# Moving the k_ba placement from GpSimd to ScalarE, with a semaphore for each placed tensor, and reordering row sums and the Z update in the GpSimd pair loop

A Trainium2 kernel in raw Bass, reviewed for correctness before it was run.

## The reference

~~~python
import numpy as np
import jax
import jax.numpy as jnp
def _softmax(x, axis=-1):
    return jax.nn.softmax(x, axis=axis)
def _gelu(x):
    return jax.nn.gelu(x, approximate=True)
def _silu(x):
    return jax.nn.silu(x)
def _sigmoid(x):
    return jax.nn.sigmoid(x)
def _layernorm(x, axis=-1, eps=1e-05):
    m = jnp.mean(x, axis=axis, keepdims=True)
    v = jnp.var(x, axis=axis, keepdims=True)
    return (x - m) / jnp.sqrt(v + eps)
def _scatter_add(tgt, idx, src, axis=0):
    return tgt.at[idx].add(src)
def _segment_sum(src, seg, n):
    return jax.ops.segment_sum(src, seg, n)
kernel_name = 'mk_adj_preln_d1_adj_r2_a1190a'
def setup_inputs(seed: int=0):
    np.random.seed(seed)
    _w = jnp.asarray
    def _rec_inputs():
        import jax
        import jax.numpy as jnp
        _gk = jax.random.key(seed)
        x = -0.0005207 + 1.001 * jax.random.normal(jax.random.fold_in(_gk, 1), (4096, 128), jnp.float32)
        _a = jax.random.bernoulli(jax.random.fold_in(_gk, 2), 0.00195312, (4096, 4096))
        _a = jnp.logical_or(_a, jnp.eye(4096, dtype=bool))
        _af = _a.astype(jnp.float32)
        _af = _af * jax.random.uniform(jax.random.fold_in(_gk, 3), (4096, 4096), jnp.float32, 0.05, 1)
        adj = _af
        return (x, adj)
    x, adj = _rec_inputs()
    def _L0_gnn_setup():
        import jax, jax.numpy as jnp
        import numpy as np
        D_IN = 128
        D_ATTN = 64
        STEPS = 2
        TOP_P = 0.9
        TAU = 1.0
        LN_EPS = 1e-05
        N_NODES = 4096
        def _top_p_attention(X, W1, W2, W3):
            q = X @ W1.T @ W2.T
            k = X @ W3.T
            logits = q @ k.T / TAU
            probs = jax.nn.softmax(logits, axis=-1)
            idx = jnp.argsort(-probs, axis=-1)
            sp = jnp.take_along_axis(probs, idx, axis=-1)
            cs = jnp.cumsum(sp, axis=-1)
            keep_sorted = cs - sp < TOP_P
            rows = jnp.arange(probs.shape[0])[:, None]
            mask = jnp.zeros(probs.shape, dtype=bool).at[rows, idx].set(keep_sorted)
            A = probs * mask
            return A / jnp.maximum(A.sum(-1, keepdims=True), 1e-12)
        key = jax.random.key(seed)
        ks = jax.random.split(key, 8)
        N, d, da, steps = (N_NODES, D_IN, D_ATTN, STEPS)
        X = jax.random.normal(ks[0], (N, d), dtype=jnp.float32)
        S = jax.random.uniform(ks[1], (N, N), dtype=jnp.float32)
        W1 = jax.random.normal(ks[2], (da, d), dtype=jnp.float32) / np.sqrt(d)
        W2 = jax.random.normal(ks[3], (da, da), dtype=jnp.float32) / np.sqrt(da)
        W3 = jax.random.normal(ks[4], (da, d), dtype=jnp.float32) / np.sqrt(d)
        U1 = jax.random.normal(ks[5], (steps, d, d), dtype=jnp.float32) / np.sqrt(d)
        U2 = jax.random.normal(ks[6], (steps, d, d), dtype=jnp.float32) / np.sqrt(d)
        ln_g = jnp.ones((d,), dtype=jnp.float32)
        ln_b = jnp.zeros((d,), dtype=jnp.float32)
        return {'X': X, 'S': S, 'W1': W1, 'W2': W2, 'W3': W3, 'U1': U1, 'U2': U2, 'ln_g': ln_g, 'ln_b': ln_b}
    _L0_gnn_all = _L0_gnn_setup()
    _L0_gnn_in = {k: v for k, v in _L0_gnn_all.items() if k in ('W1', 'W2', 'W3', 'U1', 'U2', 'ln_g', 'ln_b')}
    del _L0_gnn_all
    return {'x': x, 'adj': adj, 'L0_gnn_W1': _L0_gnn_in['W1'], 'L0_gnn_W2': _L0_gnn_in['W2'], 'L0_gnn_W3': _L0_gnn_in['W3'], 'L0_gnn_U1': _L0_gnn_in['U1'], 'L0_gnn_U2': _L0_gnn_in['U2'], 'L0_gnn_ln_g': _L0_gnn_in['ln_g'], 'L0_gnn_ln_b': _L0_gnn_in['ln_b']}
def reference(x, adj, L0_gnn_W1, L0_gnn_W2, L0_gnn_W3, L0_gnn_U1, L0_gnn_U2, L0_gnn_ln_g, L0_gnn_ln_b):
    import jax
    import jax.numpy as jnp
    def _L0_gnn_ref(X, S, W1, W2, W3, U1, U2, ln_g, ln_b):
        import jax, jax.numpy as jnp
        import numpy as np
        D_IN = 128
        D_ATTN = 64
        STEPS = 2
        TOP_P = 0.9
        TAU = 1.0
        LN_EPS = 1e-05
        N_NODES = 4096
        def _top_p_attention(X, W1, W2, W3):
            q = X @ W1.T @ W2.T
            k = X @ W3.T
            logits = q @ k.T / TAU
            probs = jax.nn.softmax(logits, axis=-1)
            idx = jnp.argsort(-probs, axis=-1)
            sp = jnp.take_along_axis(probs, idx, axis=-1)
            cs = jnp.cumsum(sp, axis=-1)
            keep_sorted = cs - sp < TOP_P
            rows = jnp.arange(probs.shape[0])[:, None]
            mask = jnp.zeros(probs.shape, dtype=bool).at[rows, idx].set(keep_sorted)
            A = probs * mask
            return A / jnp.maximum(A.sum(-1, keepdims=True), 1e-12)
        N = X.shape[0]
        R = S + jnp.eye(N, dtype=X.dtype)
        R = R / R.sum(-1, keepdims=True)
        Z = jnp.zeros_like(X)
        Xf = X
        Xa = X
        for n in range(STEPS):
            A = _top_p_attention(Xa, W1, W2, W3)
            Xf = R @ Xf
            Xa = A @ Xa
            Z = Z + Xf @ U1[n].T + Xa @ U2[n].T
        h = X + Z
        mu = h.mean(-1, keepdims=True)
        var = jnp.mean((h - mu) ** 2, axis=-1, keepdims=True)
        return (h - mu) / jnp.sqrt(var + LN_EPS) * ln_g + ln_b
    h = jnp.maximum(_layernorm(x, axis=-1), 0.0)
    x = x + _L0_gnn_ref(h, adj, L0_gnn_W1, L0_gnn_W2, L0_gnn_W3, L0_gnn_U1, L0_gnn_U2, L0_gnn_ln_g, L0_gnn_ln_b)
    return x
_drawn_inputs = setup_inputs
def setup_inputs(seed=0):
    import zlib
    import numpy as np
    out = dict(_drawn_inputs(seed))
    spreads = {'L0_gnn_ln_g': (1.0, 0.2), 'L0_gnn_ln_b': (0.0, 0.1)}
    factors = {}
    for name, (base, spread) in spreads.items():
        noise = np.random.default_rng([zlib.crc32(name.encode()), seed]).standard_normal(out[name].shape)
        drawn = base * np.exp(spread * noise) if base else spread * noise
        out[name] = jnp.asarray(drawn.astype(out[name].dtype))
    for name, factor in factors.items():
        out[name] = (out[name] * factor).astype(out[name].dtype)
    return out
~~~

## The kernel before

This version passed the check below.

Parts that the change does not touch are left out, as marked.

~~~python
import math
from contextlib import ExitStack
import concourse.bass as bass
from concourse import mybir
F32 = mybir.dt.float32
BF16 = mybir.dt.bfloat16
I32 = mybir.dt.int32
U8 = mybir.dt.uint8
ALU = mybir.AluOpType
ACT = mybir.ActivationFunctionType
AX = mybir.AxisListType
P = 128
STEPS = 2
TOP_P = 0.9
LN_EPS = 1e-5
BANK = 512
BISECTIONS = 42
ROUND = 4e-6
EVALS = (1, 2)
GUESS = ((-14.8658, -0.6017, -0.04, -0.0704, 1.6025),
         (-12.0063, -0.1983, 0.487, -0.7893, 1.3023))
SAMPLE = 1024
AHEAD = 18.0
AHEAD_AGAIN = 14.0
SHRINK = 10.0
FEW = 30.0
PIECES = 16
ROUNDS = 6
def program(nc, x, adj_t, w1, w2_t, w3_t, u1_t, u2_t, ln_g, ln_b, eye, out):
    N, D = x.shape
    DA = w1.shape[0]
    NT = N // P
    LN2 = math.log(2.0)
    LOG_NODES = math.log(N / math.sqrt(2 * math.pi))
    PAIRS = NT // 2
    CHUNK = 2 * BANK
    NC = N // CHUNK
    NB = N // BANK
    JC = 4
    AB = 4
    AC = NT // JC
    FILLS = NB + (PAIRS - 1) * (2 * NB + 2) + NB + 2
    xa_dram = nc.dram_tensor("xa_next", [N, D], F32, kind="Internal").ap()
    xf_dram = nc.dram_tensor("xf_next", [N, D], F32, kind="Internal").ap()
    z_dram = nc.dram_tensor("z_sum", [N, D], F32, kind="Internal").ap()
    def tiled(ap):
        return ap.rearrange("(t p) d -> p t d", p=P)
    with ExitStack() as ctx:
        def sb(name, shape, dt=F32):
            return ctx.enter_context(nc.sbuf_tensor(name, shape, dt))
        def sem(name):
            return ctx.enter_context(nc.semaphore(name))
        ps_logits = ctx.enter_context(nc.psum_tensor("ps_logits", [P, 2, CHUNK], F32))
        ps_turn = ctx.enter_context(nc.psum_tensor("ps_turn", [P, 2, BANK], F32))
        ps_att = ctx.enter_context(nc.psum_tensor("ps_att", [P, BANK], F32))
        ps_adj = ctx.enter_context(nc.psum_tensor("ps_adj", [P, BANK], F32))
# ... lines 57 to 63 left out
        k_ab = sb("k_ab", [P, N], BF16)
        k_ba = sb("k_ba", [P, N], BF16)
        k_ca = sb("k_ca", [P, N], BF16)
        adj_buf = sb("adj_buf", [P, AB, JC, 2 * P])
        row_acc = sb("row_acc", [P, 4, 2 * P])
# ... lines 69 to 76 left out
        zeros = sb("zeros", [P, 1])
        wq2 = sb("wq2", [D, 2, DA])
        wk2 = sb("wk2", [D, 2, DA])
        u_eye = sb("u_eye", [D, 2, 2 * D])
        u_last = sb("u_last", [D, 2, D])
# ... lines 82 to 88 left out
        unused = sb("unused", [P, N], U8)
        w1_sb = below[0:DA, 0:D]
        w2t_sb = below[0:DA, D:D + DA]
        gain = below[:, 0:D]
        shift = below[:, D:2 * D]
        small = sb("small", [P, 8 * PIECES])
        window = sb("window", [P, 8 * ROUNDS])
        window_sum = sb("window_sum", [P, 8 * ROUNDS])
        window_tmp = sb("window_tmp", [P, 8 * ROUNDS])
        bad = sb("bad", [P, 32])
        bad_t = sb("bad_t", [P, 32])
        bad_any = sb("bad_any", [P, 8])
        raw = sb("raw", [P, 2, 4])
        mass_of = sb("mass_of", [P, 2])
        expo = sb("expo", [P, 2, 4])
        point = sb("point", [P, 2, 4])
        top_of = sb("top_of", [P, 2])
        g = sb("g", [P, 2, 20])
        row_tmp = sb("row_tmp", [P, 2])
        row_sum = sb("row_sum", [P, 2])
        minus_one = sb("minus_one", [P, 1])
        halves = sb("halves", [P, 1])
        def build_tile(tile, tiles=2):
            return probs_t[:, tile:tile + tiles, :].rearrange("p a b -> p (a b)")
        x_t = [build_tile(2 * i) for i in range(2)]
        rest = [[build_tile(4 + 4 * i + 2 * w) for w in range(2)] for i in range(2)]
        part = [[[build_tile(12 + 6 * i + 3 * w + m, 1).bitcast(BF16) for m in range(3)] for w in range(2)]
                for i in range(2)]
        loaded_x = sem("loaded_x")
        loaded_w = sem("loaded_w")
        normed = sem("normed")
        squared = sem("squared")
        consts = sem("consts")
        wq_ready = sem("wq_ready")
        w_ready = sem("w_ready")
        xt_ready = sem("xt_ready")
        xt_copied = sem("xt_copied")
        qk_ready = sem("qk_ready")
        part1_ready = sem("part1_ready")
        part1_sub = sem("part1_sub")
        qk_split = sem("qk_split")
        part3_ready = sem("part3_ready")
        k_placed = sem("k_placed")
        logits_ready = sem("logits_ready")
        logits_taken = sem("logits_taken")
        max_ready = sem("max_ready")
        exp_ready = sem("exp_ready")
        masked = sem("masked")
        stats_ready = sem("stats_ready")
        guess_ready = sem("guess_ready")
        point_ready = sem("point_ready")
        density_ready = sem("density_ready")
        nodes_ready = sem("nodes_ready")
        eval_ready = sem("eval_ready")
        turn_full = sem("turn_full")
        turn_free = sem("turn_free")
        att_done = sem("att_done")
        att_copied = sem("att_copied")
        adj_done = sem("adj_done")
        adj_copied = sem("adj_copied")
        adj_loaded = [sem(f"adj_loaded{c}") for c in range(AB)]
        adj_used = sem("adj_used")
        adj_summed = sem("adj_summed")
        rows_done = sem("rows_done")
        rows_copied = sem("rows_copied")
        row_inv_ready = sem("row_inv_ready")
        x_pair_ready = sem("x_pair_ready")
        fin_ready = sem("fin_ready")
        z_ready = sem("z_ready")
        z_base_loaded = sem("z_base_loaded")
        stored = sem("stored")
        step_loaded = sem("step_loaded")
        step_done = sem("step_done")
        dve_seq = sem("dve_seq")
        pool_seq = sem("pool_seq")
        final_loaded = sem("final_loaded")
        final_stat = sem("final_stat")
        final_ready = sem("final_ready")
        out_stored = sem("out_stored")
        block = ctx.enter_context(nc.Block())
        def fill_base(step, p):
            return FILLS * step + NB + (p - 1) * (2 * NB + 2)
        def pairs(eng, body):
            body(0)
# ... lines 173 to 185 left out
        STORES = 3
# ... lines 187 to 189 left out
        def _(sp):
# ... lines 191 to 196 left out
            for b, u_t in enumerate((u2_t, u1_t)):
                sp.dma_start(u_eye[:, b, 0:D], u_t[0]).then_inc(loaded_w, 16)
                sp.dma_start(u_eye[:, b, D:2 * D], eye).then_inc(loaded_w, 16)
                sp.dma_start(u_last[:, b, :], u_t[1]).then_inc(loaded_w, 16)
            def load_adj(step, p, chunks=range(AC)):
                sp.to_reg(p * (2 * P) * 4)
                n = AC * (PAIRS * step + p)
                for c in chunks:
                    src = adj_t[c * JC * P:(c + 1) * JC * P, bass.ts(p, 2 * P)].rearrange("(j q) i -> q j i", q=P)
                    if not (step == 0 and is_first(p) and c < AB):
# ... lines 207 to 209 left out
                        elif is_first(p):
                            sp.wait_ge(adj_summed, AC * PAIRS)
                    sp.dma_start(adj_buf[:, c % AB], src).then_inc(adj_loaded[c % AB], 16)
            def rows(ap, p):
# ... lines 214 to 226 left out
            for step in range(STEPS):
                def body(p):
                    if step == 1 and not is_first(p):
                        load_base(p - 1)
                    load_adj(step, p, range(AB, AC))
                    if not is_first(p):
                        store(step, p - 1)
# ... lines 234 to 257 left out
        def _(pe):
            pe.wait_ge(loaded_w, 16 * 11)
            for half in range(2):
                mm = pe.matmul(ps_att[:, half * DA:(half + 1) * DA], w1_sb, w2t_sb, start=True, stop=True)
            mm.then_inc(wq_ready, 1)
            def build_qk(step):
                for g in range(NB):
                    n = NB * step + g
                    if step == 0 and g == 0:
                        pe.wait_ge(normed, 1)
# ... lines 268 to 272 left out
                    if g > 0:
                        product(n - 1)
                product(NB * step + NB - 1)
            def turn_x(step, g):
                n = NB * step + g
                if n >= 2:
                    pe.wait_ge(xt_copied, n - 1)
                for j in range(BANK // P):
                    mm = pe.transpose(ps_turn[:, g % 2, j * P:(j + 1) * P], xa[:, 4 * g + j, :], eye_sb[:])
                mm.then_inc(xt_ready, 1)
            def product(n):
# ... lines 284 to 286 left out
                for w, weight in enumerate((wq2, wk2)):
                    mm = pe.matmul(ps_logits[:, n % 2, w * BANK:(w + 1) * BANK], weight[:].rearrange("p a b -> p (a b)"),
                                   x_t[n % 2], start=True, stop=True)
                mm.then_inc(qk_ready, 1)
            def logits_of(step, t, chunks=range(NC)):
                for c in chunks:
# ... lines 293 to 295 left out
                    for b in range(2):
                        dst = ps_logits[:, c % 2, b * BANK:(b + 1) * BANK]
                        cols = slice((2 * c + b) * BANK, (2 * c + b + 1) * BANK)
                        for m, (q, k) in enumerate(((q_ab, k_ab), (q_ab, k_ba), (q_ac, k_ca))):
                            mm = pe.matmul(dst, q[:, bass.ts(t, P)], k[:, cols], start=(m == 0), stop=(m == 2))
                    mm.then_inc(logits_ready, 1)
            def turn(step, t, par, base):
                pe.wait_ge(masked, NT * step + t + 1)
                for f in range(NB):
                    if not (isinstance(base, int) and base + f < 2):
                        pe.wait_ge(turn_free, base + f - 1)
                    for j in range(BANK // P):
                        blk = BANK // P * f + j
                        mm = pe.transpose(ps_turn[:, f % 2, j * P:(j + 1) * P], probs[:, par, blk * P:(blk + 1) * P],
                                          eye_sb[:])
                    mm.then_inc(turn_full, 1)
            def row_sums(p):
                pe.wait_ge(adj_summed, (p + 1) * AC)
                if not is_first(p):
                    pe.wait_ge(att_copied, p)
# ... lines 316 to 320 left out
            def att_product(step, p, turned, tiles):
                if 0 in tiles:
                    pe.wait_ge(turn_free, turned)
                    if not (isinstance(p, int) and step == 0 and p == 0):
                        pe.wait_ge(att_copied, PAIRS * step + p)
                for j in tiles:
                    mm = pe.matmul(ps_att[:, 0:2 * P], xa[:, j, :], probs_t[:, j, :], start=(j == 0), stop=(j == NT - 1))
                if NT - 1 in tiles:
                    mm.then_inc(att_done, 1)
            def adj_product(step, p, chunks):
                n = PAIRS * step + p
                for c in chunks:
                    if c == 0 and not (isinstance(n, int) and n == 0):
                        pe.wait_ge(adj_copied, n)
                    pe.wait_ge(adj_loaded[c % AB], (n * (AC // AB) + c // AB + 1) * 16)
                    for j in range(JC):
                        mm = pe.matmul(ps_adj[:, 0:2 * P], xf[:, JC * c + j, :], adj_buf[:, c % AB, j, :],
                                       start=(c == 0 and j == 0), stop=False, skip_group_check=True)
                    mm.then_inc(adj_used, 1)
                if c < AC - 1:
                    return
                pe.wait_ge(x_pair_ready, n + 1)
                for tile in range(2):
                    mm = pe.matmul(ps_adj[:, tile * P:(tile + 1) * P], x_pair[:, tile, :], eye_sb[:], start=False,
                                   stop=(tile == 1), skip_group_check=True)
                mm.then_inc(adj_done, 1)
            def finish(step, p, base):
                n = PAIRS * step + p
                width = 2 * D if step == 0 else D
                for b, (src, ready) in enumerate(((att_t, att_copied), (adj_out_t, adj_copied))):
                    pe.wait_ge(ready, n + 1)
                    pe.wait_ge(turn_free, base + b - 1)
                    for tile in range(2):
                        mm = pe.matmul(ps_turn[:, b, tile * 2 * D:tile * 2 * D + width], src[:, tile * P:(tile + 1) * P],
                                       (u_eye if step == 0 else u_last)[:, b, :], start=True, stop=True)
                    mm.then_inc(turn_full, 1)
            for step in range(STEPS):
                build_qk(step)
                pe.wait_ge(qk_split, NB * (step + 1))
                pe.wait_ge(k_placed, NB * (step + 1))
                logits_of(step, 0)
                logits_of(step, 1)
                def body(p):
                    if not is_last(p):
                        logits_of(step, 2 * p + 2, range(0, 2))
                    if not is_first(p):
                        base = fill_base(step, p)
                        turn(step, 2 * p - 1, 1, base)
                        if step == 0:
                            row_sums(p - 1)
                        att_product(step, p - 1, base + NB, range(0, 3 * NT // 4))
                    if not is_last(p):
                        logits_of(step, 2 * p + 2, range(2, NC))
                    if not is_first(p):
                        att_product(step, p - 1, base + NB, range(3 * NT // 4, NT))
                    if not is_last(p):
                        logits_of(step, 2 * p + 3, range(0, 2))
                    turn(step, 2 * p, 0, FILLS * step if is_first(p) else base + NB)
                    adj_product(step, p, range(0, AC // 2))
                    if not is_first(p):
                        finish(step, p - 1, base + 2 * NB)
                    adj_product(step, p, range(AC // 2, 3 * AC // 4))
                    if not is_last(p):
                        logits_of(step, 2 * p + 3, range(2, NC))
                    adj_product(step, p, range(3 * AC // 4, AC))
                pairs(pe, body)
                base = fill_base(step, PAIRS)
                turn(step, NT - 1, 1, base)
                if step == 0:
                    row_sums(PAIRS - 1)
                att_product(step, PAIRS - 1, base + NB, range(NT))
                finish(step, PAIRS - 1, base + NB)
                pe.drain().then_inc(step_done, 1)
        @block.scalar
        def _(act):
            act.wait_ge(squared, 1)
            act.activation(logits[:], xa[:].rearrange("p t d -> p (t d)"), ACT.Square).then_inc(squared, 1)
            act.wait_ge(squared, 3)
            act.activation(stat[:, 3, :], stat[:, 2, :], ACT.Sqrt).then_inc(squared, 1)
            act.wait_ge(wq_ready, 1)
            act.activation(wq2[:].rearrange("p a b -> p (a b)"), ps_att[:, 0:2 * DA], ACT.Copy).then_inc(w_ready, 1)
            def build_qk(step):
                first, end = NB * step, NB * (step + 1)
                take_x(first)
                for n in range(first, end):
                    if n + 1 < end:
                        take_x(n + 1)
                    i = n % 2
                    act.wait_ge(qk_ready, n + 1)
                    if n >= 2:
                        act.wait_ge(qk_split, n - 1)
                        act.wait_ge(k_placed, n - 1)
                    for w in range(2):
                        act.activation(part[i][w][0], ps_logits[:, i, w * BANK:(w + 1) * BANK], ACT.Copy)\
                            .then_inc(part1_ready, 1)
                    for w in range(2):
                        act.wait_ge(part1_sub, 2 * n + w + 1)
                        act.activation(part[i][w][1], rest[i][w], ACT.Copy).then_inc(part1_ready, 1)
            def take_x(n):
                act.wait_ge(xt_ready, n + 1)
                if n >= 2:
                    act.wait_ge(qk_ready, n - 1)
                act.activation(x_t[n % 2], ps_turn[:, n % 2, :], ACT.Copy).then_inc(xt_copied, 1)
            def sample(step, t, par):
                n = NT * step + t
                sampled = unused[:, 0:SAMPLE]
                act.wait_ge(max_ready, n + 1)
                if not (isinstance(n, int) and n == 0):
                    act.wait_ge(eval_ready, evals(step, t))
                act.activation(sampled, logits[:, 0:SAMPLE], ACT.Copy, accum_out=raw[:, par, 0:1])\
                    .then_inc(stats_ready, 1)
                act.wait_ge(stats_ready, 2 * n + 1)
                act.activation(sampled, logits[:, 0:SAMPLE], ACT.Square, bias=neg_max[:, par:par + 1],
                               accum_out=raw[:, par, 1:2]).then_inc(stats_ready, 1)
            def exp_of(step, t, par):
                act.activation(probs[:, par, :], logits[:], ACT.Exp, bias=neg_max[:, par:par + 1],
                               accum_out=mass_of[:, par:par + 1]).then_inc(exp_ready, 1)
            def measure(step, t, par, between=None):
                for m in range(EVALS[step]):
                    n = moves(step, t) + m
                    act.wait_ge(guess_ready, guesses(step, t) + m + 1)
                    act.activation(point[:, par, 0:1], expo[:, par, 0:1], ACT.Exp).then_inc(point_ready, 1)
                    act.wait_ge(point_ready, n + 1)
                    if m == 0:
                        act.wait_ge(exp_ready, NT * step + t + 1)
                        act.wait_ge(stats_ready, 2 * (NT * step + t + 1))
                    else:
                        act.wait_ge(eval_ready, 2 * n)
                    act.activation(unused[:], probs[:, par, :], ACT.Relu, scale=-1.0, bias=point[:, par, 0:1],
                                   accum_out=raw[:, par, 2:3]).then_inc(eval_ready, 1)
                    act.wait_ge(density_ready, n + 1)
                    act.activation(point[:, par, 1:4], expo[:, par, 1:4], ACT.Exp).then_inc(nodes_ready, 1)
                    act.wait_ge(eval_ready, 2 * n + 1)
                    act.activation(unused[:], probs[:, par, :], ACT.Sign, scale=-1.0, bias=point[:, par, 0:1],
                                   accum_out=raw[:, par, 3:4]).then_inc(eval_ready, 1)
                    if m == 0 and between:
                        between()
            def take_turned(base, par):
                for f in range(NB):
                    act.wait_ge(turn_full, base + f + 1)
                    act.activation(probs_t[:, 4 * f:4 * f + 4, par * P:(par + 1) * P],
                                   ps_turn[:, f % 2, :].rearrange("p (j i) -> p j i", i=P),
                                   ACT.Copy).then_inc(turn_free, 1)
            def copy_adj(step, p):
                n = PAIRS * step + p
                act.wait_ge(adj_done, n + 1)
                if not (isinstance(n, int) and n == 0):
                    act.wait_ge(turn_full, fill_of_finish(step, p - 1))
                act.activation(adj_out_t[:], ps_adj[:, 0:2 * P], ACT.Copy).then_inc(adj_copied, 1)
            def fill_of_finish(step, p):
                if isinstance(p, int) and p < 0:
                    return FILLS * step
                return fill_base(step, p + 1) + 2 * NB + 2
            def copy_att(step, p):
                n = PAIRS * step + p
                act.wait_ge(att_done, n + 1)
                if step == 0:
                    if not (isinstance(p, int) and p == 0):
                        act.wait_ge(row_inv_ready, p)
                    act.activation(row_sum[:], ps_att[:, 2 * P:2 * P + 2], ACT.Copy).then_inc(rows_copied, 1)
                act.activation(att_t[:], ps_att[:, 0:2 * P], ACT.Copy).then_inc(att_copied, 1)
            def take_finished(step, p, base, b):
                width = 2 * D if step == 0 else D
                act.wait_ge(turn_full, base + b + 1)
                if b == 0:
                    act.wait_ge(masked, NT * step + 2 * p + 2)
                    if not (step == 0 and isinstance(p, int) and p == 0):
                        act.wait_ge(stored, stored_before(step, p))
                        act.wait_ge(z_ready, PAIRS * step + p)
                elif step == 0:
                    act.wait_ge(row_inv_ready, p + 1)
                inv = kept_inv if b == 0 else row_inv
                for tile in range(2):
                    last = act.activation(fin[:, b, tile, 0:width], ps_turn[:, b, tile * 2 * D:tile * 2 * D + width],
                                          ACT.Copy, scale=inv[:, bass.ds(2 * p + tile, 1)])
                    last.then_inc(fin_ready, 1)
                act.drain().then_inc(turn_free, 1)
            for step in range(STEPS):
                build_qk(step)
                act.wait_ge(qk_split, NB * (step + 1))
                act.wait_ge(k_placed, NB * (step + 1))
                sample(step, 0, 0)
                exp_of(step, 0, 0)
                measure(step, 0, 0)
                sample(step, 1, 1)
                def body(p):
                    base = fill_base(step, p)
                    if not is_first(p):
                        take_turned(base, 1)
                    exp_of(step, 2 * p + 1, 1)
                    measure(step, 2 * p + 1, 1, None if is_first(p) else lambda: copy_adj(step, p - 1))
                    if not is_first(p):
                        copy_att(step, p - 1)
                    if not is_last(p):
                        sample(step, 2 * p + 2, 0)
                    take_turned(FILLS * step if is_first(p) else base + NB, 0)
                    if not is_last(p):
                        exp_of(step, 2 * p + 2, 0)
                        measure(step, 2 * p + 2, 0)
                        sample(step, 2 * p + 3, 1)
                    if not is_first(p):
                        take_finished(step, p - 1, base + 2 * NB, 0)
                        take_finished(step, p - 1, base + 2 * NB, 1)
                pairs(act, body)
                base = fill_base(step, PAIRS)
                copy_adj(step, PAIRS - 1)
                take_turned(base, 1)
                copy_att(step, PAIRS - 1)
                take_finished(step, PAIRS - 1, base + NB, 0)
                take_finished(step, PAIRS - 1, base + NB, 1)
            act.wait_ge(final_stat, 1)
            act.activation(logits[:], xa[:].rearrange("p t d -> p (t d)"), ACT.Square).then_inc(final_stat, 1)
            act.wait_ge(final_stat, 3)
            act.activation(stat[:, 3, :], stat[:, 2, :], ACT.Sqrt).then_inc(final_stat, 1)
        @block.gpsimd
        def _(pool):
            pool.memset(ones[:], 1.0).then_inc(consts, 1)
            pool.memset(zeros[:], 0.0).then_inc(consts, 1)
            pool.memset(minus_one[:], -1.0).then_inc(consts, 1)
            pool.memset(halves[:], -0.5).then_inc(consts, 1)
            pool.wait_ge(consts, 4)
            no_x = zeros[:].unsqueeze(2).to_broadcast([P, 2, D])
            no_row = zeros[:].unsqueeze(2).to_broadcast([P, JC, 2 * P])
            def sum_rows(p, chunks):
                for c in chunks:
                    if c == 0 and not is_first(p):
                        pool.wait_ge(rows_done, p)
                    pool.wait_ge(adj_loaded[c % AB], (p * (AC // AB) + c // AB + 1) * 16)
                    if c == 0:
                        pool.tensor_tensor(row_acc[:], adj_buf[:, c], no_row, ALU.add).then_inc(adj_summed, 1)
                    else:
                        pool.wait_ge(adj_summed, p * AC + c)
                        pool.tensor_tensor(row_acc[:], row_acc[:], adj_buf[:, c % AB], ALU.add)\
                            .then_inc(adj_summed, 1)
# ... lines 555 to 640 left out
                    link(pool.tensor_scalar(few, sign, 0.5, few, mul, add))
                    link(pool.tensor_scalar(few, few, N / 2.0 + AHEAD - FEW, 2.0, ALU.is_gt, mul))
                    if m > 0:
                        link(pool.tensor_scalar(scale, sign, sign0, 0.5, sub, mul))
                        link(pool.tensor_scalar(scale, scale, -1.0, scale, mul, high))
                        link(pool.tensor_scalar(scale, scale, SHRINK, None, add))
                        link(pool.tensor_tensor(scale, scale, minus_one[:], ALU.pow))
                        link(pool.tensor_scalar(scale, x0, SHRINK, scale, add, mul))
                        link(pool.tensor_scalar(move, move, scale, None, mul))
                    link(pool.tensor_scalar(move, move, 1.0, -1.0, low, high))
                else:
                    link(pool.tensor_scalar(move, move, offset, 1.0, add, low))
                    link(pool.tensor_scalar(move, move, -1.0, None, high))
                link(pool.tensor_scalar(grown, move, tilt, 1.0, mul, add))
                link(pool.tensor_scalar(move, move, grown, 0.9, mul, low))
                if not last:
                    link(pool.tensor_scalar(x, move, -0.9, x, high, add))
                    pool.sem_inc(guess_ready, 1)
                    link(pool.tensor_scalar(sign0, sign, 0.0, None, add))
                    density(par)
                else:
                    link(pool.tensor_scalar(move, move, -0.9, None, high))
                    link(pool.tensor_scalar(grown, move, 0.5, 1.0, mul, add))
                    link(pool.tensor_scalar(grown, grown, move, 1.0, mul, add))
                    link(pool.tensor_scalar(top_of[:, par:par + 1], grown, cut, few, mul, high))
                    pool.sem_inc(guess_ready, 1)
            def guess(step, t, par, between=None):
                first_guess(step, t, par)
                if between:
                    between()
                for m in range(EVALS[step]):
                    next_guess(step, t, par, m)
            def place_k(step):
                lo, hi = slice(0, DA), slice(DA, 2 * DA)
                for g in range(NB):
                    n = NB * step + g
                    cols = slice(g * BANK, (g + 1) * BANK)
                    parts = part[n % 2][1]
                    pool.wait_ge(part3_ready, n + 1)
                    pool.tensor_copy(k_ba[lo, cols], parts[1][lo, :])
                    pool.tensor_copy(k_ba[hi, cols], parts[0][hi, :])
                    pool.tensor_copy(k_ca[lo, cols], parts[2][lo, :])
                    pool.tensor_copy(k_ca[hi, cols], parts[0][hi, :]).then_inc(k_placed, 1)
            for step in range(STEPS):
                place_k(step)
                if step == 0:
                    pool.wait_ge(normed, 2)
                else:
                    pool.wait_ge(step_loaded, 32)
                def body(p):
                    n = PAIRS * step + p
                    if not (isinstance(n, int) and n == 0):
                        pool.wait_ge(adj_done, n)
                    rows_in = xf[:, bass.ts(p, 2), :]
                    pool.tensor_tensor(x_pair[:], rows_in, no_x, ALU.add).then_inc(x_pair_ready, 1)
                    guess(step, 2 * p + 1, 1, (lambda: sum_rows(p, range(0, 2))) if step == 0 else None)
                    if step == 0:
                        sum_rows(p, range(2, 4))
                    if not is_last(p):
                        guess(step, 2 * p + 2, 0)
                    if not is_first(p):
                        add_z(step, p - 1)
                    if step == 0:
                        sum_rows(p, range(4, AC))
                guess(step, 0, 0)
                pairs(pool, body)
                add_z(step, PAIRS - 1)
                pool.wait_ge(z_ready, PAIRS * (step + 1))
                pool.sem_inc(step_done, 1)
        @block.vector
        def _(dve):
            chain = [0]
            def link(ins):
                chain[0] += 1
                ins.then_inc(dve_seq, 1)
                dve.wait_ge(dve_seq, chain[0])
            def restart():
                dve.sem_clear(dve_seq)
                chain[0] = 0
            def spread(v):
                return v.unsqueeze(2).to_broadcast([P, NT, D])
            dve.wait_ge(loaded_x, 16)
            link(dve.memset(bad[:], 0.0))
            link(dve.tensor_reduce(stat[:, 0, :], xa[:], AX.X, ALU.add))
            link(dve.tensor_scalar(stat[:, 1, :], stat[:, 0, :], 1.0 / D, None, ALU.mult))
            dve.tensor_tensor(xa[:], xa[:], spread(stat[:, 1, :]), ALU.subtract).then_inc(squared, 1)
            dve.wait_ge(squared, 2)
            link(dve.tensor_reduce(stat[:, 0, :], logits[:].rearrange("p (t d) -> p t d", d=D), AX.X, ALU.add))
            dve.tensor_scalar(stat[:, 2, :], stat[:, 0, :], 1.0 / D, LN_EPS, ALU.mult, ALU.add).then_inc(squared, 1)
            dve.wait_ge(squared, 4)
            link(dve.reciprocal(stat[:, 4, :], stat[:, 3, :]))
            link(dve.tensor_tensor(xa[:], xa[:], spread(stat[:, 4, :]), ALU.mult))
            link(dve.tensor_scalar(xa[:], xa[:], 0.0, None, ALU.max))
            dve.tensor_copy(xf[:], xa[:]).then_inc(normed, 1)
            dve.wait_ge(normed, 1)
            dve.sem_inc(normed, 1)
            def build_qk(step):
                lo, hi = slice(0, DA), slice(DA, 2 * DA)
                for g in range(NB):
                    n = NB * step + g
                    i = n % 2
                    cols = slice(g * BANK, (g + 1) * BANK)
                    for w in range(2):
                        dve.wait_ge(part1_ready, 4 * n + w + 1)
                        dve.tensor_tensor(rest[i][w], ps_logits[:, i, w * BANK:(w + 1) * BANK], part[i][w][0],
                                          ALU.subtract).then_inc(part1_sub, 1)
                    for w in (1, 0):
                        if w == 1:
                            dve.tensor_copy(q_ab[lo, cols], part[i][0][0][lo, :])
                            dve.tensor_copy(q_ac[lo, cols], part[i][0][0][lo, :])
                            dve.tensor_copy(k_ab[lo, cols], part[i][1][0][lo, :])
                        dve.wait_ge(part1_ready, 4 * n + 2 + w + 1)
                        ins = dve.tensor_tensor(part[i][w][2], rest[i][w], part[i][w][1], ALU.subtract)
                        if w == 1:
                            ins.then_inc(part3_ready, 1)
                            dve.tensor_copy(k_ab[hi, cols], part[i][1][1][hi, :])
                        else:
                            link(ins)
                            dve.tensor_copy(q_ab[hi, cols], part[i][0][1][hi, :])
                            dve.tensor_copy(q_ac[hi, cols], part[i][0][2][hi, :]).then_inc(qk_split, 1)
            def taking(step, t, par):
                first = NC * NT * step + NC * t
                def take(c):
                    dve.wait_ge(logits_ready, first + c + 1)
                    if c == 0 and not (isinstance(first, int) and first == 0):
                        dve.wait_ge(exp_ready, NT * step + t)
                    dve.tensor_scalar(logits[:, c * CHUNK:(c + 1) * CHUNK], ps_logits[:, c % 2, :], 1.0, None,
                                      ALU.mult, ALU.max, accum_out=chunk_max[:, c:c + 1]).then_inc(logits_taken, 1)
                def maximum():
                    dve.wait_ge(logits_taken, first + NC)
                    dve.tensor_reduce(neg_max[:, par:par + 1], chunk_max[:], AX.X, ALU.max, negate=True)\
                        .then_inc(max_ready, 1)
# ... lines 773 to 944 left out
def kernel(x, adj, L0_gnn_W1, L0_gnn_W2, L0_gnn_W3, L0_gnn_U1, L0_gnn_U2, L0_gnn_ln_g, L0_gnn_ln_b):
# ... lines 946 to 961 left out
    args = [nc.dram_tensor(n, a.shape, F32, kind="ExternalInput").ap() for n, a in arrays.items()]
    out = nc.dram_tensor("out", arrays["x"].shape, F32, kind="ExternalOutput").ap()
# ... lines 964 to 967 left out
~~~

## The change

The change takes work off GpSimd in the query/key build: ScalarE, which already produces the first two bf16 parts, now copies them into `k_ba`, and GpSimd fills only `k_ca`. The single `k_placed` semaphore becomes `k_ba_placed` and `k_ca_placed`, and every consumer waits on both. In the pair loop of step 0, GpSimd also finishes the last four adjacency row sums before it adds the previous pair's Z. GpSimd's share in releasing the adjacency buffers thus no longer waits for the finished products.

~~~diff
--- before.py
+++ after.py
@@ -127,9 +127,10 @@
         part1_ready = sem("part1_ready")
         part1_sub = sem("part1_sub")
         qk_split = sem("qk_split")
         part3_ready = sem("part3_ready")
-        k_placed = sem("k_placed")
+        k_ba_placed = sem("k_ba_placed")
+        k_ca_placed = sem("k_ca_placed")
         logits_ready = sem("logits_ready")
         logits_taken = sem("logits_taken")
         max_ready = sem("max_ready")
         exp_ready = sem("exp_ready")
@@ -356,9 +357,10 @@
                     mm.then_inc(turn_full, 1)
             for step in range(STEPS):
                 build_qk(step)
                 pe.wait_ge(qk_split, NB * (step + 1))
-                pe.wait_ge(k_placed, NB * (step + 1))
+                pe.wait_ge(k_ca_placed, NB * (step + 1))
+                pe.wait_ge(k_ba_placed, NB * (step + 1))
                 logits_of(step, 0)
                 logits_of(step, 1)
                 def body(p):
                     if not is_last(p):
@@ -400,23 +402,29 @@
             act.wait_ge(wq_ready, 1)
             act.activation(wq2[:].rearrange("p a b -> p (a b)"), ps_att[:, 0:2 * DA], ACT.Copy).then_inc(w_ready, 1)
             def build_qk(step):
                 first, end = NB * step, NB * (step + 1)
+                lo, hi = slice(0, DA), slice(DA, 2 * DA)
                 take_x(first)
                 for n in range(first, end):
                     if n + 1 < end:
                         take_x(n + 1)
                     i = n % 2
                     act.wait_ge(qk_ready, n + 1)
                     if n >= 2:
                         act.wait_ge(qk_split, n - 1)
-                        act.wait_ge(k_placed, n - 1)
+                        act.wait_ge(k_ca_placed, n - 1)
+                        act.wait_ge(k_ba_placed, n - 1)
                     for w in range(2):
                         act.activation(part[i][w][0], ps_logits[:, i, w * BANK:(w + 1) * BANK], ACT.Copy)\
                             .then_inc(part1_ready, 1)
                     for w in range(2):
                         act.wait_ge(part1_sub, 2 * n + w + 1)
                         act.activation(part[i][w][1], rest[i][w], ACT.Copy).then_inc(part1_ready, 1)
+                    act.wait_ge(part1_ready, 4 * n + 4)
+                    cols = slice((n - first) * BANK, (n - first + 1) * BANK)
+                    act.activation(k_ba[lo, cols], part[i][1][1][lo, :], ACT.Copy)
+                    act.activation(k_ba[hi, cols], part[i][1][0][hi, :], ACT.Copy).then_inc(k_ba_placed, 1)
             def take_x(n):
                 act.wait_ge(xt_ready, n + 1)
                 if n >= 2:
                     act.wait_ge(qk_ready, n - 1)
@@ -497,9 +505,10 @@
                 act.drain().then_inc(turn_free, 1)
             for step in range(STEPS):
                 build_qk(step)
                 act.wait_ge(qk_split, NB * (step + 1))
-                act.wait_ge(k_placed, NB * (step + 1))
+                act.wait_ge(k_ca_placed, NB * (step + 1))
+                act.wait_ge(k_ba_placed, NB * (step + 1))
                 sample(step, 0, 0)
                 exp_of(step, 0, 0)
                 measure(step, 0, 0)
                 sample(step, 1, 1)
@@ -676,12 +685,10 @@
                     n = NB * step + g
                     cols = slice(g * BANK, (g + 1) * BANK)
                     parts = part[n % 2][1]
                     pool.wait_ge(part3_ready, n + 1)
-                    pool.tensor_copy(k_ba[lo, cols], parts[1][lo, :])
-                    pool.tensor_copy(k_ba[hi, cols], parts[0][hi, :])
                     pool.tensor_copy(k_ca[lo, cols], parts[2][lo, :])
-                    pool.tensor_copy(k_ca[hi, cols], parts[0][hi, :]).then_inc(k_placed, 1)
+                    pool.tensor_copy(k_ca[hi, cols], parts[0][hi, :]).then_inc(k_ca_placed, 1)
             for step in range(STEPS):
                 place_k(step)
                 if step == 0:
                     pool.wait_ge(normed, 2)
@@ -697,12 +704,12 @@
                     if step == 0:
                         sum_rows(p, range(2, 4))
                     if not is_last(p):
                         guess(step, 2 * p + 2, 0)
+                    if step == 0:
+                        sum_rows(p, range(4, AC))
                     if not is_first(p):
                         add_z(step, p - 1)
-                    if step == 0:
-                        sum_rows(p, range(4, AC))
                 guess(step, 0, 0)
                 pairs(pool, body)
                 add_z(step, PAIRS - 1)
                 pool.wait_ge(z_ready, PAIRS * (step + 1))
~~~

## The check

The check is the build for the chip, then a run in the instruction-level simulator with its race detector on. The run must end, and the outputs must be finite and agree with the reference within bounds. The ways it can end:

A. it passes
B. a data race: two accesses to the same memory (SBUF, PSUM or DRAM) that nothing orders, a PSUM bank conflict among them
C. a semaphore race: a wait that different increments can meet, or an increment or clear that is not ordered with a wait and can change what the wait sees
D. deadlock or hang: instructions wait on each other for ever, whether the build finds the cycle, the simulator stops, or the run times out
E. NaN or inf turns up in an output or on the way
F. wrong values: finite, but they differ from the reference by more than the check allows
G. a read of memory that was never written or still holds another tile's data, or an access out of bounds
H. the build refuses the kernel: no space, an operand or instruction that the hardware rules do not allow, or a check of the builder such as low-precision accumulation
I. the chip stops the program with an error

## The review, before the run

Sizes: N=4096, NT=32, PAIRS=16, NB=8, AC=8, AB=4, DA=64.

**Read after write on the parts.** ScalarE now reads `part[i][1][1][lo]` and `part[i][1][0][hi]`, which it wrote itself. Program order on one engine does not make that safe. `act.wait_ge(part1_ready, 4 * n + 4)` closes it, because trip n posts exactly four increments and only ScalarE increments this semaphore. DVE reads the same parts at the same time, which is harmless.

**Reuse of the parts.** Trip n+2 overwrites `part[i]`. Before that, ScalarE waits for `qk_split`, `k_ca_placed` and `k_ba_placed`, each at n-1 in the numbering of the later trip. At n=8 (start of step 1) the value is 7, which covers trip 6, the previous user of i=0. `part[i][1][2]` is rewritten by DVE only after the later `part1_ready`, so the `k_ca_placed` wait reaches it through ScalarE.

**Writing k_ba in step 1 while step 0 logits might read it.** Previously GpSimd was held by `part3_ready`. Now ScalarE is held by `act.wait_ge(qk_ready, n + 1)`. TensorE posts that after every step 0 matmul in its order, so the old readers are done.

**Readers of k_ba.** TensorE waits for both semaphores at `NB * (step + 1)`, which is 8 and then 16. ScalarE makes eight `k_ba_placed` increments per step and GpSimd eight `k_ca_placed`. Only the second `k_ba` copy increments. DVE with `qk_split` and the old GpSimd code already relied on a later in-order instruction covering earlier ones. On ScalarE a copy with no increment of its own is new, so it deserves a look, but that queue is strict FIFO as well.

**Reuse of probs_t.** The parts alias `probs_t`. ScalarE waits for `qk_split` and both placement semaphores before `sample`, hence before any `take_turned`.

**Contents.** Old: lo from `parts[1]`, hi from `parts[0]`, with `parts = part[n % 2][1]`. New: the same sources, and `(n - first) * BANK` equals the old g*BANK. A bf16-to-bf16 `ACT.Copy` with no scale is exact. The lo and hi slices start at partitions 0 and 64 on both sides.

**k_ca on GpSimd.** `parts[0]` comes from ScalarE. `part3_ready` is posted by a DVE subtraction that itself waited for `part1_ready` 4n+4, so both inputs are ordered.

**Deadlock in the build.** The new copies need nothing beyond ScalarE's own increments. DVE's waits for trip n are met before the copies, so no cycle arises.

**GpSimd reorder, the place that deserves the least trust.** `sum_rows(p, range(4, AC))` now precedes `add_z(step, p - 1)`. It needs chunks 4..7 of pair p loaded. SP issues `load_adj(step, p, range(AB, AC))` before `store(step, p - 1)`, so it does not need this trip's Z. Those loads need chunks 0..3 used by TensorE and summed by GpSimd; both sums come earlier in the body.

TensorE runs `adj_product(step, p, range(0, AC // 2))` before `finish(step, p - 1, ...)`. `add_z(p - 1)` depends on the finished products, so it already lay behind those matmuls. The new edge closes no cycle. ScalarE's `z_ready` wait in `take_finished(p - 1)` asks for p-1, supplied by the preceding trip.

**Row accumulator.** `sum_rows` still chains on `adj_summed`, p*8+c, in the same chunk order. The first chunk still waits for `rows_done`. The step 1 wait for `AC * PAIRS` = 128 still matches the total.

**Remaining doubt.** Some lines are not shown; a leftover `k_placed` there would stop the build. Every visible use is renamed. One more semaphore leaves the count near 55.

Chances: A 92%, B 3%, C 1%, D 2%, E 0.3%, F 0.7%, G 0.2%, H 0.7%, I 0.1%.

Forecast: A.

## The result

The version passed the check.

## An earlier try

An earlier version of this change failed with a semaphore race:

~~~text
SemaphoreRace: Activation (I-2170) waits for semaphore $114 k_placed >= 2, which can be met by Pool (I-3178) (incremented it to 2) and also by Activation (I-2163) (incremented it to 3): on hardware the wait may pass after either.
~~~

From that version to this one:

~~~diff
--- before.py
+++ after.py
@@ -122,19 +122,20 @@
         wq_ready = sem("wq_ready")
         w_ready = sem("w_ready")
         xt_ready = sem("xt_ready")
         xt_copied = sem("xt_copied")
         qk_ready = sem("qk_ready")
         part1_ready = sem("part1_ready")
         part1_sub = sem("part1_sub")
         qk_split = sem("qk_split")
         part3_ready = sem("part3_ready")
-        k_placed = sem("k_placed")
+        k_ba_placed = sem("k_ba_placed")
+        k_ca_placed = sem("k_ca_placed")
         logits_ready = sem("logits_ready")
         logits_taken = sem("logits_taken")
         max_ready = sem("max_ready")
         exp_ready = sem("exp_ready")
         masked = sem("masked")
         stats_ready = sem("stats_ready")
         guess_ready = sem("guess_ready")
         point_ready = sem("point_ready")
         density_ready = sem("density_ready")
@@ -351,19 +352,20 @@
                     pe.wait_ge(ready, n + 1)
                     pe.wait_ge(turn_free, base + b - 1)
                     for tile in range(2):
                         mm = pe.matmul(ps_turn[:, b, tile * 2 * D:tile * 2 * D + width], src[:, tile * P:(tile + 1) * P],
                                        (u_eye if step == 0 else u_last)[:, b, :], start=True, stop=True)
                     mm.then_inc(turn_full, 1)
             for step in range(STEPS):
                 build_qk(step)
                 pe.wait_ge(qk_split, NB * (step + 1))
-                pe.wait_ge(k_placed, 2 * NB * (step + 1))
+                pe.wait_ge(k_ca_placed, NB * (step + 1))
+                pe.wait_ge(k_ba_placed, NB * (step + 1))
                 logits_of(step, 0)
                 logits_of(step, 1)
                 def body(p):
                     if not is_last(p):
                         logits_of(step, 2 * p + 2, range(0, 2))
                     if not is_first(p):
                         base = fill_base(step, p)
                         turn(step, 2 * p - 1, 1, base)
                         if step == 0:
@@ -404,29 +406,30 @@
                 lo, hi = slice(0, DA), slice(DA, 2 * DA)
                 take_x(first)
                 for n in range(first, end):
                     if n + 1 < end:
                         take_x(n + 1)
                     i = n % 2
                     act.wait_ge(qk_ready, n + 1)
                     if n >= 2:
                         act.wait_ge(qk_split, n - 1)
-                        act.wait_ge(k_placed, 2 * (n - 1))
+                        act.wait_ge(k_ca_placed, n - 1)
+                        act.wait_ge(k_ba_placed, n - 1)
                     for w in range(2):
                         act.activation(part[i][w][0], ps_logits[:, i, w * BANK:(w + 1) * BANK], ACT.Copy)\
                             .then_inc(part1_ready, 1)
                     for w in range(2):
                         act.wait_ge(part1_sub, 2 * n + w + 1)
                         act.activation(part[i][w][1], rest[i][w], ACT.Copy).then_inc(part1_ready, 1)
                     act.wait_ge(part1_ready, 4 * n + 4)
                     cols = slice((n - first) * BANK, (n - first + 1) * BANK)
                     act.activation(k_ba[lo, cols], part[i][1][1][lo, :], ACT.Copy)
-                    act.activation(k_ba[hi, cols], part[i][1][0][hi, :], ACT.Copy).then_inc(k_placed, 1)
+                    act.activation(k_ba[hi, cols], part[i][1][0][hi, :], ACT.Copy).then_inc(k_ba_placed, 1)
             def take_x(n):
                 act.wait_ge(xt_ready, n + 1)
                 if n >= 2:
                     act.wait_ge(qk_ready, n - 1)
                 act.activation(x_t[n % 2], ps_turn[:, n % 2, :], ACT.Copy).then_inc(xt_copied, 1)
             def sample(step, t, par):
                 n = NT * step + t
                 sampled = unused[:, 0:SAMPLE]
                 act.wait_ge(max_ready, n + 1)
@@ -497,19 +500,20 @@
                 inv = kept_inv if b == 0 else row_inv
                 for tile in range(2):
                     last = act.activation(fin[:, b, tile, 0:width], ps_turn[:, b, tile * 2 * D:tile * 2 * D + width],
                                           ACT.Copy, scale=inv[:, bass.ds(2 * p + tile, 1)])
                     last.then_inc(fin_ready, 1)
                 act.drain().then_inc(turn_free, 1)
             for step in range(STEPS):
                 build_qk(step)
                 act.wait_ge(qk_split, NB * (step + 1))
-                act.wait_ge(k_placed, 2 * NB * (step + 1))
+                act.wait_ge(k_ca_placed, NB * (step + 1))
+                act.wait_ge(k_ba_placed, NB * (step + 1))
                 sample(step, 0, 0)
                 exp_of(step, 0, 0)
                 measure(step, 0, 0)
                 sample(step, 1, 1)
                 def body(p):
                     base = fill_base(step, p)
                     if not is_first(p):
                         take_turned(base, 1)
                     exp_of(step, 2 * p + 1, 1)
@@ -677,19 +681,19 @@
                     next_guess(step, t, par, m)
             def place_k(step):
                 lo, hi = slice(0, DA), slice(DA, 2 * DA)
                 for g in range(NB):
                     n = NB * step + g
                     cols = slice(g * BANK, (g + 1) * BANK)
                     parts = part[n % 2][1]
                     pool.wait_ge(part3_ready, n + 1)
                     pool.tensor_copy(k_ca[lo, cols], parts[2][lo, :])
-                    pool.tensor_copy(k_ca[hi, cols], parts[0][hi, :]).then_inc(k_placed, 1)
+                    pool.tensor_copy(k_ca[hi, cols], parts[0][hi, :]).then_inc(k_ca_placed, 1)
             for step in range(STEPS):
                 place_k(step)
                 if step == 0:
                     pool.wait_ge(normed, 2)
                 else:
                     pool.wait_ge(step_loaded, 32)
                 def body(p):
                     n = PAIRS * step + p
                     if not (isinstance(n, int) and n == 0):
~~~

## Why

**One semaphore per incrementing engine.** This is the point on which the change turns, and the earlier try shows it. There ScalarE and GpSimd both incremented `k_placed`, and ScalarE waited with `act.wait_ge(k_placed, 2 * (n - 1))`. The first trip that waits is n=2, so the target is 2.

By then ScalarE has posted its own increments for n=0 and n=1. Those two alone reach 2, with none from GpSimd. The tool reported that the wait "can be met by Pool (I-3178) (incremented it to 2) and also by Activation (I-2163) (incremented it to 3)".

The hazard behind the message is a real one. At n=2 ScalarE overwrites `part[0][1][0]`. GpSimd's copy for g=0 reads the hi half of it, in `pool.tensor_copy(k_ca[hi, cols], parts[0][hi, :])`. The wait on `qk_split` does not cover GpSimd's copy, so no line shown would have held ScalarE back. Whether wrong values would have followed was not run.

In the passing version `act.wait_ge(k_ca_placed, n - 1)` counts GpSimd alone. Each trip posts one increment, in order, so n-1 means that trips 0 to n-2 are done. Trip n-2 is the last user of `part[n % 2]`. At n=8 the target is 7, which covers trip 6. `k_ba_placed` counts ScalarE alone in the same way.

**ScalarE reading its own parts.** Each trip posts four `part1_ready` increments, two per loop over `w`, and in the code shown only ScalarE posts them. `act.wait_ge(part1_ready, 4 * n + 4)` therefore means that both sources of the `k_ba` copies are complete. A version without this line was not run.

**Readers of `k_ba`.** TensorE, the reader, and ScalarE, before `sample`, wait for `NB * (step + 1)` on each semaphore, which is 8 and then 16, equal to the increments posted. The lo copy carries no increment. It is covered because the hi copy follows it on the same engine, and the check accepted this.

**Rewriting `k_ba` in step 1.** ScalarE is held by `act.wait_ge(qk_ready, n + 1)`. TensorE posts that from a matmul placed after all of step 0's logits matmuls, and the Trainium skill's TensorE page says matmuls complete in program order.

**GpSimd reorder.** `sum_rows(p, range(4, AC))` now stands before `add_z(step, p - 1)`. It needs chunks 4 to 7 loaded. SP issues `load_adj(step, p, range(AB, AC))` before `store(step, p - 1)`. TensorE runs `adj_product(step, p, range(0, AC // 2))` before `finish(step, p - 1, base + 2 * NB)`. GpSimd sums chunks 0 to 3 earlier in the same body. So, in the code shown, nothing needed for chunks 4 to 7 stands behind this trip's Z.

A plausible slip is the store placed before those loads on SP. If `store` waits for this Z, SP would be stuck there while GpSimd, in `sum_rows`, waited for chunk 4. This was not run.

**Numbers.** The sources and columns are as before, since `n - first` equals the old g. Only bf16 to bf16 copies moved engine.

**Not settled.** The diff between the two tries leaves the reorder untouched, so the earlier one had it too. That try stopped on its semaphore race, so of the two runs only the final pass supports the reorder. The bodies of `add_z`, `store` and part of `load_adj` are left out. No timing is shown.

## On a chip

The lo copy into `k_ba` has no increment and relies on the hi copy finishing after it; the Trainium skill's PSUM page calls ScalarE's queue strict FIFO, but nothing shown measures this pair on a chip. Nothing shown says whether the new order in GpSimd's pair loop is faster there.

## The review in hindsight

The forecast was right. The step that decided it was counting increments engine by engine: "ScalarE makes eight `k_ba_placed` increments per step and GpSimd eight `k_ca_placed`", together with "only ScalarE increments this semaphore" for `part1_ready`. That, with the n=8 example for the reuse of the parts, closes the hazard which the earlier try had open.

The flaw is one of emphasis. The review counts the increments of the two semaphores but never says why one shared counter would not do. It names the GpSimd reorder as the place of least trust, yet the ScalarE wait before it overwrites `part[i]` is where a neighbouring version failed. One line of arithmetic would have shown it: with a shared counter, ScalarE's own two increments reach the target of 2 at n=2 without GpSimd.

The treatment of the reorder was sound. It placed SP's loads and TensorE's chunks 0 to 3 ahead of anything that needs this trip's Z.

## What to carry to other kernels

When work that signals one semaphore is split over two engines and a wait on it can be met by different sets of their increments, give each engine its own semaphore and make consumers wait on both. Doubling the target of a shared counter is not enough wherever one engine can run ahead and supply the other's share. Check this first where the waiting engine is itself one of the incrementers: count its own increments up to the wait and see whether they alone meet it.
